# A change to a kernel

A Trainium2 kernel in Tile for eight cores. Each change is traced through the code before it is run; then its result is given, and at the end why.

## The inputs

From the reference program:

~~~python
kernel_name = 'mk_hybrid_d1_jaxref_r8_e00b52'
~~~

The reference program's inputs, by name, type and shape, before any split over the cores:

~~~text
L0_attn_a_x: bfloat16 [8, 512, 128]
L0_attn_a_w_qkv: bfloat16 [3072, 128]
L0_attn_a_w_fproj: bfloat16 [64, 32]
L0_attn_a_b_fproj: bfloat16 [64]
L0_attn_a_w_out: bfloat16 [128, 1024]
L0_attn_a_b_out: bfloat16 [128]
L0_attn_b_wq: bfloat16 [128, 128]
L0_attn_b_bq: bfloat16 [128]
L0_attn_b_wk: bfloat16 [128, 128]
L0_attn_b_bk: bfloat16 [128]
L0_attn_b_wv: bfloat16 [128, 128]
L0_attn_b_bv: bfloat16 [128]
L0_attn_b_wo: bfloat16 [128, 128]
L0_attn_b_bo: bfloat16 [128]
L0_ffn_w1: bfloat16 [512, 128]
L0_ffn_b1: bfloat16 [512]
L0_ffn_w2: bfloat16 [128, 512]
L0_ffn_b2: bfloat16 [128]
~~~

## The kernel

This version passes the check below. Parts that the changes do not touch are left out, as marked.

~~~python
import numpy as np
import ml_dtypes
from concourse import mybir
from concourse.libnrt import PhysicalAddress
from concourse.replica_groups import get_dma_mask_from_physical, logical_to_physical_core_id
BF = mybir.dt.bfloat16
F32 = mybir.dt.float32
ACT = mybir.ActivationFunctionType
ALU = mybir.AluOpType
AX = mybir.AxisListType
def input_shard_spec():
    return {"L0_attn_a_x": (("core_a", "core_b", "hbm"), None, None)}
C_ID, C_COS, C_SIN, C_FOUR, C_KM, C_VM, C_JM, C_M4, C_E0 = 0, 128, 640, 1152, 1664, 1728, 1856, 2112, 2116
C_VM2 = 2628
C_END = 2756
R_B1, R_BO, R_B2, R_BBO, R_BQ, R_BK, R_BV, R_END = 0, 512, 640, 768, 896, 1024, 1152, 1280
def _consts():
    c = np.zeros((128, C_END), np.float64)
    c[:, C_ID:C_ID + 128] = np.eye(128)
    freqs = (10000.0 ** (-np.arange(0, 64, 2, dtype=np.float32) / np.float32(64))).astype(np.float32)
    pos = np.arange(512).astype(np.float32)[:, None]
    ang = (pos * freqs).astype(np.float32)
# ... lines 23 to 38 left out
    for t in range(4):
        for h in range(16):
            for j in range(4):
                if j > t:
                    c[:, C_JM + t * 64 + h * 4 + j] = -1e30
    for h in range(16):
        for j in range(2):
            c[h * 2 + j, C_VM2 + h * 8:C_VM2 + h * 8 + 8] = 1.0
    c[0, C_E0:C_E0 + 512] = 1.0
    for p in range(128):
        c[p, C_M4 + (p // 8) % 4] = 1.0
    return c.astype(np.float32).astype(ml_dtypes.bfloat16)
def _routes(arm):
    first, node = arm.logical - arm.logical % 8, int(arm) // 128
    phys = [logical_to_physical_core_id(first + r, node) for r in range(8)]
    masks = {r: get_dma_mask_from_physical(phys[r], phys[0]) for r in range(1, 8)}
    return PhysicalAddress.from_phys(phys[0], node_id=node), masks
ORDER = """
gelu1 x10 bnu0 agu0 epu0 ceu0 pwu0 x11 b1 slu0 cb1 bnu1 wp tru0 ctu0 agu1 wp wp wp upf00 epu1 upf02 ceu1 pwu1 upf03
gef00 upf01 ds0 chA gef03 dn00 slu1 gef02 wo dn03 gef01 tru1 dn02 ctu1 wp dn01 upf11 upf12 x20 ds1 gef11 upf10 upf13
bnb0 gef12 dn11 gef13 agb0 wp dn12 gef10 epb0 wp dn13 ceb0 pwb0 exp wp dn10 x21 slb0 bnb1 wp wp wp wp trb0 m0 ctb0
agb1 cm0 wp wp q0 epb1 ceb1 pwb1 km0 v0 cq0 mk0 k0 ckm0 cv0 xm0 late ck0 kx0 wo vm0 slb1 is0 s01 vx0 mx0 si0 m1 trb1
mk1 ie0 s00 e01 ctb1 su0 q1 rc0 k1 cq1 e00 s11 cm1 ai0 xm1 mk3 km1 at0 vm1 mk2 e11 s10 ckm1 kx1 ck1 in0 cat0 e10 s31
vx1 ir0 is1 im0 v1 e31 mx1 s30 si1 cv1 bo0 in1 ie1 cbo0 e30 rb0 s21 ir1 su1 im1 x30 wp bo1 e21 rc1 s20 x3b0 cbo1 ai1
rb1 at1 e20 x31 in3 x3b1 bng0 fs0 ir3 cat1 im3 gelu2 agg0 in2 epg0 ceg0 pwg0 bo3 ir2 im2 cbo3 chB wp ws wp bo2 rb3
slg0 cbo2 cnt x33 ccnt ws wp rb2 x3b3 bng3 x32 agg3 wp wp trg0 x3b2 epg3 bad ceg3 pwg3 ctg0 bng2 wp wp wp upg01 agg2
upg03 epg2 upg00 slg3 geg01 pwg2 upg02 ceg2 trg3 geg03 ctg3 fd1 slg2 geg00 trg2 fd3 geg02 ctg2 fd0 fd2 yv ya
""".split()
ON_ACT = """cat1 cbo2 cbo3 ck0 ckm0 cm0 cq0 ctb0 ctg0 ctu0 cv0""".split()
def kernel(tc, ins, outs):
    nc = tc.nc
    out = outs[0]
    g = lambda n: ins["L0_" + n]
    PE, V, S, G = nc.tensor, nc.vector, nc.scalar, nc.gpsimd
    EN = mybir.EngineType
    ctab = nc.inline_tensor(_consts())
    with tc.sbuf_pool(name="w", bufs=1) as wp, tc.sbuf_pool(name="rot", bufs=3) as rp, \
            tc.sbuf_pool(name="pt", bufs=2) as ptp, tc.sbuf_pool(name="sm", bufs=4) as sp, \
            tc.psum_pool(name="ps", bufs=2) as pp:
        tiles = {}
        def T(shape, dt, name):
            if name not in tiles:
                tiles[name] = wp.tile(shape, dt, name=name)
            return tiles[name]
        table = [None, None]
        def load_table(name):
            if table[1] is None:
                table[0] = S.preload_act_table_set(name).ins
            else:
                with tc.issue_after(table[1]):
                    table[0] = S.preload_act_table_set(name).ins
        def act(*a, **k):
            if table[0] is None:
                table[1] = S.activation(*a, **k).ins
            else:
                with tc.issue_after(table[0]):
                    table[1] = S.activation(*a, **k).ins
        x = T([128, 4, 128], BF, "x")
        nc.sync.dma_start(out=x[:], in_=g("attn_a_x")[0].rearrange("(t p) e -> p t e", t=4))
        c = T([128, C_END], BF, "c")
        nc.scalar.dma_start(out=c[:, 0:128], in_=ctab[:, 0:128])
        wT = T([128, 3, 1024], BF, "wT")
        for i in range(3):
            nc.sync.dma_start_transpose(out=wT[:, i:i + 1], in_=g("attn_a_w_qkv")[1024 * i:1024 * i + 1024, :])
        wf = T([64, 32], BF, "wf")
        wfT = T([33, 2, 64], BF, "wfT")
# ... lines 105 to 109 left out
        load_table("natural_log_exp_and_others")
        nc.sync.dma_start(out=c[:, C_KM:C_END], in_=ctab[:, C_KM:C_END])
        woaT = T([128, 8, 128], BF, "woaT")
        wbT = T([128, 4, 128], BF, "wbT")
        w1 = T([128, 4, 128], BF, "w1")
        nc.sync.dma_start(out=w1[:], in_=g("ffn_w1").rearrange("(b p) e -> p b e", p=128))
        w2 = T([128, 512], BF, "w2")
        nc.sync.dma_start(out=w2[:], in_=g("ffn_w2")[:, :])
        for i, n in enumerate(("wq", "wk", "wv", "wo")):
            nc.sync.dma_start_transpose(out=wbT[:, i:i + 1], in_=g("attn_b_" + n)[:, :])
        nc.sync.dma_start_transpose(out=woaT[:], in_=g("attn_a_w_out")[:, :])
        zz = T([128, 512], BF, "zz")
        V.memset(zz[:], 0.0)
# ... lines 123 to 137 left out
        for n, o, w in (("ffn_b1", R_B1, 512), ("attn_a_b_out", R_BO, 128), ("ffn_b2", R_B2, 128), ("attn_b_bo", R_BBO, 128),
                        ("attn_b_bq", R_BQ, 128), ("attn_b_bk", R_BK, 128), ("attn_b_bv", R_BV, 128)):
            nc.sync.dma_start(out=rz[0:1, o:o + w], in_=g(n)[:].unsqueeze(0))
        e0 = c[:, C_E0:C_E0 + 512]
        ident = c[:, C_ID:C_ID + 128]
        cos, sin = c[:, C_COS:C_COS + 512], c[:, C_SIN:C_SIN + 512]
        def ps(tag, dt=F32):
            n = {"s": 2048, "p": 1024, "o": 1024}[tag] // (2 if dt == F32 else 1)
            return pp.tile([128, n], dt, name=tag, tag=tag)
        def stats(xt, cs):
            st = sp.tile([128, 4, 6], F32, name="st")
            for t in cs:
                V.bn_stats(out=st[:, t], in_=xt[:, t])
            return st
        def aggregate(st, cs):
            mv = sp.tile([128, 4, 2], F32, name="mv")
            for t in cs:
                V.bn_aggr(out=mv[:, t], in_=st[:, t])
            return mv
        def apply(xn, xt, mv, rs, cs):
            for t in cs:
                V.tensor_scalar(out=xn[:, t], in0=xt[:, t], scalar1=mv[:, t, 0:1], scalar2=rs[:, t:t + 1],
                                op0=ALU.subtract, op1=ALU.mult)
        def ln_stats(xt, cs):
            mv = aggregate(stats(xt, cs), cs)
            rs = sp.tile([128, 4], F32, name="rs")
            r2 = rs[:, cs[0]:cs[-1] + 1]
            V.tensor_scalar(out=r2, in0=mv[:, cs[0]:cs[-1] + 1, 1], scalar1=1e-5, scalar2=None, op0=ALU.add)
            G.tensor_tensor(out=r2, in0=r2, in1=half[:, 0:len(cs)], op=ALU.pow)
            return mv, rs
        def ln_center(xt, name, cs, mr):
            xc = T([128, 4, 128], BF, name + "c")
            for t in cs:
                V.tensor_scalar(out=xc[:, t], in0=xt[:, t], scalar1=mr[0][:, t, 0:1], scalar2=None, op0=ALU.subtract)
        def ln_scale(name, cs, mr):
            xc, xn = T([128, 4, 128], BF, name + "c"), T([128, 4, 128], BF, name + "n")
            for t in cs:
                V.tensor_scalar(out=xn[:, t], in0=xc[:, t], scalar1=mr[1][:, t:t + 1], scalar2=None, op0=ALU.mult)
        def ln_transpose(name, h, eng):
            xn, xT = T([128, 4, 128], BF, name + "n"), T([128, 512], BF, name + "T")
            pst = ps("o", BF)
            for i in range(2):
                PE.transpose(pst[:, i * 128:(i + 1) * 128], xn[:, 2 * h + i], ident)
            copy(eng, xT[:, 256 * h:256 * h + 256], pst[:, 0:256])
            return xT
        def copy(eng, o, i):
            if eng is S:
                S.copy(out=o, in_=i)
            else:
                eng.tensor_copy(out=o, in_=i)
# ... lines 188 to 190 left out
        xn1 = T([128, 4, 128], BF, "xn1")
        oa = T([128, 8, 4, 128], BF, "oa")
        rsum = T([128, 128], F32, "rsum")
        ri_all = rsum[:, 0:64].rearrange("p (h t e) -> p h t e", t=4, e=1)
        def warm(n, tag="s", cols=512):
            for i in range(n):
                pz = ps(tag)
                PE.matmul(pz[:, 0:cols], lhsT=zz[:, 0:128], rhs=zz[:, 0:cols], start=True, stop=True)
        def rotate_w(p, eng):
            f = slice(128 * p, 128 * p + 128)
            copy(eng, wR[:, :, f].rearrange("k j (h two i) -> k j h two i", h=2, two=2),
                 wT[:, 0:2, f].rearrange("k j (h i two) -> k j h two i", h=2, two=2)[:, :, :, ::-1, :])
        rope_t = {}
        both_cos = cos.unsqueeze(1).to_broadcast([128, 2, 512])
        both_sin = sin.unsqueeze(1).to_broadcast([128, 2, 512])
        def rope_tiles(p, names):
            d = rope_t.setdefault(p, {})
            for n in names:
                d[n] = rp.tile([128, 2, 512], BF, name=n)
            return d
        def rope_end(p, eng):
            d = rope_t[p]
            qk, t1, t2 = d["qk"], d["t1"], d["t2"]
            (G if p >= 3 else V).tensor_tensor(out=qk[:, 0], in0=t1[:, 0], in1=t2[:, 0], op=ALU.add)
            eng.tensor_tensor(out=qk[:, 1], in0=t1[:, 1], in1=t2[:, 1], op=ALU.add)
        def proj(p, j, tag="p"):
            d = rope_tiles(p, ("qk", "t1", "t2")) if j == 0 else rope_t[p]
            t1, t2 = d["t1"], d["t2"]
            w = (wT if j < 2 else wR)[:, j % 2, 128 * p:128 * p + 128]
            pq = ps(tag)
            PE.matmul(pq[:, 0:512], lhsT=w, rhs=xT[:], start=True, stop=True)
            if p == 0 and j >= 2:
                S.copy(out=t2[:, j % 2], in_=pq[:, 0:512])
                V.tensor_tensor(out=t2[:, j % 2], in0=t2[:, j % 2], in1=sin, op=ALU.mult)
            else:
                V.tensor_tensor(out=(t1 if j < 2 else t2)[:, j % 2], in0=pq[:, 0:512], in1=(cos if j < 2 else sin), op=ALU.mult)
            if j < 2 and not (p == 0 and j == 1):
                G.tensor_tensor(out=t1[:, j], in0=t1[:, j], in1=fT[:], op=ALU.add)
            if p == 0 and j == 2:
                V.tensor_tensor(out=t1[:, 1], in0=t1[:, 1], in1=fT[:], op=ALU.add)
            if j == 3:
                rope_end(p, V)
        queue = [nc.sync]
        def project(p, j):
            d = rope_tiles(p, ("qs", "rt")) if j == 0 else rope_t[p]
            pq = ps("p")
            PE.matmul(pq[:], lhsT=wT[:, j, 128 * p:128 * p + 128], rhs=xT[:], start=True, stop=True)
            V.tensor_copy(out=d["qs"][:, j], in_=pq[:])
            if j == 1:
                for h in range(2):
                    for two in range(2):
                        o = 64 * h + 32 * two
                        queue[0].dma_start(out=d["rt"][o:o + 32], in_=d["qs"][64 * h + 1 - two:64 * h + 64:2])
        def rope_cos(p):
            d = rope_tiles(p, ("t1",))
            V.tensor_tensor(out=d["t1"][:], in0=d["qs"][:], in1=both_cos, op=ALU.mult)
            G.dma_start(out=d["t1"][:], in_=fT[:].unsqueeze(1).to_broadcast([128, 2, 512]), accum_op=ALU.add)
        def rope_sin(p):
            d = rope_tiles(p, ("t2", "qk"))
            V.tensor_tensor(out=d["t2"][:], in0=d["rt"][:], in1=both_sin, op=ALU.mult)
            rope_end(p, G)
        pts, pos = {}, {}
        def scores(p, jt):
            if jt == 0:
                pts[p] = ptp.tile([128, 4, 2, 512], BF, name="pt")
            qk = rope_t[p]["qk"]
            pss = ps("s")
            for h in range(2):
                r = slice(h * 64, h * 64 + 64)
                PE.matmul(pss[:, h * 512:(h + 1) * 512], lhsT=qk[r, 1, jt * 128:(jt + 1) * 128],
                          rhs=qk[r, 0], start=True, stop=True)
            act(pts[p][:, jt].rearrange("p a b -> p (a b)"), pss[:], ACT.Exp, scale=0.125)
        scaling = []
        def attend_finish(hh):
            pov = pos[hh][:, 0:260].rearrange("p (i e) -> p i e", e=65)
            V.reciprocal(out=ri_all[:, hh], in_=pov[:, :, 64:65])
            scaling.append((hh, pov))
        def attend_scale():
            for hh, pov in scaling:
                V.tensor_tensor(out=oa[:, hh // 2, :, 64 * (hh % 2):64 * (hh % 2) + 64], in0=pov[:, :, 0:64],
                                in1=ri_all[:, hh].to_broadcast([128, 4, 64]), op=ALU.mult)
            del scaling[:]
        def attend(p, h, its):
            hh = 2 * p + h
            if its[0] == 0:
                pos[hh] = ps("o")
            po = pos[hh]
            for it in its:
                for jt in range(4):
                    PE.matmul(po[:, it * 65:it * 65 + 65], lhsT=pts[p][:, jt, h, it * 128:(it + 1) * 128],
                              rhs=va[:, jt, hh], start=jt == 0, stop=jt == 3)
            if its[-1] == 3:
                attend_finish(hh)
        def attend_by_key(p, jt):
            for h in range(2):
                hh = 2 * p + h
                if jt == 0:
                    pos[hh] = ps("o")
                for it in range(4):
                    PE.matmul(pos[hh][:, it * 65:it * 65 + 65], lhsT=pts[p][:, jt, h, it * 128:(it + 1) * 128],
                              rhs=va[:, jt, hh], start=jt == 0 and it == 0, stop=jt == 3, skip_group_check=True)
                if jt == 3:
                    attend_finish(hh)
        al1 = T([128, 4], F32, "al1")
        al2 = T([128, 1], F32, "al2")
        s1 = T([128, 512], BF, "s1")
        s2 = T([128, 512], BF, "s2")
        sa, sb = T([128, 512], BF, "sa"), T([128, 512], BF, "sb")
        w1T = T([128, 512], BF, "w1T")
        w2T = T([128, 512], BF, "w2T")
        m4x = T([128, 4, 128], BF, "m4x")
        perm = T([128, 4, 96], BF, "perm")
        def late_mask():
            G.memset(perm[:].rearrange("p a b -> p (a b)"), 0.0)
            G.tensor_copy(out=perm[:, :, 32:64], in_=ident.rearrange("p (q s) -> p s q", s=4))
            G.tensor_copy(out=m4x[:], in_=c[:, C_M4:C_M4 + 4].unsqueeze(2).to_broadcast([128, 4, 128]))
        def late_w1():
            w1f = w1[:].rearrange("p a b -> p (a b)")
            V.tensor_reduce(out=al1[:], in_=w1[:], axis=AX.X, op=ALU.add, apply_absolute_value=True)
            V.tensor_scalar(out=al1[:], in0=al1[:], scalar1=1.0 / 128, scalar2=None, op0=ALU.mult)
            V.tensor_scalar(out=sa[:], in0=w1f, scalar1=0.0, scalar2=None, op0=ALU.is_gt)
            V.tensor_scalar(out=sb[:], in0=w1f, scalar1=0.0, scalar2=None, op0=ALU.is_lt)
            G.tensor_tensor(out=s1[:], in0=sa[:], in1=sb[:], op=ALU.subtract)
        def scale_w1():
            for b in range(4):
                V.tensor_scalar(out=s1[:, b * 128:(b + 1) * 128], in0=s1[:, b * 128:(b + 1) * 128],
                                scalar1=al1[:, b:b + 1], scalar2=None, op0=ALU.mult)
        def transpose_w1():
            nc.sync.dma_start_transpose(out=w1T[:].rearrange("p (a b) -> p a b", b=128), in_=s1[:])
        def transpose_w2():
            nc.sync.dma_start_transpose(out=w2T[:].rearrange("p (a b) -> p a b", b=128), in_=s2[:])
        def late_w2():
            V.tensor_reduce(out=al2[:], in_=w2[:], axis=AX.X, op=ALU.add, apply_absolute_value=True)
            V.tensor_scalar(out=al2[:], in0=al2[:], scalar1=1.0 / 512, scalar2=None, op0=ALU.mult)
            V.tensor_scalar(out=sa[:], in0=w2[:], scalar1=0.0, scalar2=al2[:], op0=ALU.is_gt, op1=ALU.mult)
            V.tensor_scalar(out=sb[:], in0=w2[:], scalar1=0.0, scalar2=al2[:], op0=ALU.is_lt, op1=ALU.mult)
            G.tensor_tensor(out=s2[:], in0=sa[:], in1=sb[:], op=ALU.subtract)
        oT = T([128, 8, 4, 128], BF, "oT")
        def o_transposes(ps_, tag="p"):
            pw_ = ps(tag, BF)
            for i, p in enumerate(ps_):
                for t in range(4):
                    k = i * 4 + t
                    PE.transpose(pw_[:, k * 128:(k + 1) * 128], oa[:, p, t], ident)
            V.tensor_copy(out=oT[:, ps_[0]:ps_[0] + len(ps_)].rearrange("p a t b -> p (a t b)"), in_=pw_[:, 0:512 * len(ps_)])
        def o_transposed(p):
            nc.sync.dma_start_transpose(out=oT[:, p], in_=oa[:, p].rearrange("p t f -> p (t f)"))
        yacc = []
        def out_start():
            del yacc[:]
            for h in range(2):
                yacc.append(ps("p"))
                for i in range(2):
                    PE.matmul(yacc[h][:, i * 128:(i + 1) * 128], lhsT=e0[:, 0:128], rhs=rz[:, R_BO:R_BO + 128],
                              start=i == 0, stop=False, skip_group_check=True)
        def out_proj(p, ts=(0, 1, 2, 3)):
            for t in ts:
                PE.matmul(yacc[t // 2][:, (t % 2) * 128:(t % 2) * 128 + 128], lhsT=oT[:, p, t], rhs=woaT[:, p],
                          start=False, stop=p == 7, skip_group_check=True)
        def vproj(t):
            pv = ps("s")
            for n in range(2):
                PE.matmul(pv[:, n * 512:(n + 1) * 512], lhsT=xT[:, t * 128:(t + 1) * 128],
                          rhs=wT[:, 2, 512 * n:512 * n + 512], start=True, stop=True)
            S.copy(out=va[:, t, :, 0:64], in_=pv[:].rearrange("p (h d) -> p h d", d=64))
        fill = {
            0: [lambda: vproj(2), lambda: rotate_w(2, G)],
            1: [lambda: vproj(3)],
            9: [lambda: o_transposed(0)],
            13: [lambda: o_transposed(1)],
            17: [lambda: o_transposed(2)],
            18: [out_start],
            20: [lambda: out_proj(0)],
            21: [lambda: o_transposed(3), lambda: out_proj(1)],
            22: [lambda: out_proj(2), late_mask],
            23: [late_w1],
            25: [lambda: o_transposed(4), scale_w1, lambda: out_proj(3)],
            26: [transpose_w1, late_w2],
            27: [lambda: G.memset(every[:].rearrange("p h r e -> p (h r e)").bitcast(F32), 0.0)],
            28: [lambda: out_proj(4)],
            29: [lambda: o_transposed(5), transpose_w2],
            30: [lambda: o_transposed(6)],
        }
        for i in range(2):
            fill[i].insert(0, lambda j=i: proj(1, 2 + j))
        for i in range(4):
            fill.setdefault(2 + i, []).insert(0, lambda j=i: proj(2, j))
        for p in range(3, 8):
            for step, f in ((4 * p - 12, lambda p=p: project(p, 0)), (4 * p - 11, lambda p=p: project(p, 1)),
                            (4 * p - 10, lambda p=p: rope_cos(p)), (4 * p - 6, lambda p=p: rope_sin(p))):
                fill.setdefault(step, []).insert(0, f)
        ALL = {EN.PE, EN.DVE, EN.Activation, EN.Pool}
        with tc.manual_schedule(engines=ALL | {EN.SP}):
            warm(6)
            mv = aggregate(stats(x, range(4)), range(4))
            lv = sp.tile([128, 4], F32, name="lv")
            rs = sp.tile([128, 4], F32, name="rs")
# ... lines 388 to 393 left out
            rotate_w(0, S)
            warm(3)
            pst = ps("o", BF)
            for t in range(4):
# ... lines 398 to 402 left out
            rotate_w(1, G)
            proj(0, 0)
            proj(0, 1)
            proj(0, 2, "s")
            proj(0, 3, "s")
            vproj(0)
            proj(1, 0)
            vproj(1)
            proj(1, 1)
            for i in range(32):
                p, j = i // 4, i % 4
                scores(p, j)
                if 1 <= p < 7:
                    attend(p - 1, j // 2, ((0, 1), (2, 3))[j % 2])
                elif p == 7 and j < 2:
                    attend(6, j, (0, 1, 2, 3))
                elif p == 7:
                    attend_by_key(7, j - 2)
                for k, f in enumerate(fill.get(i, ())):
                    f()
                    if k == 0:
                        attend_scale()
                attend_scale()
            attend_by_key(7, 2)
            out_proj(5)
            attend_by_key(7, 3)
            out_proj(6)
            for h in range(2):
                ts = slice(2 * h, 2 * h + 2)
                for hh, pov in scaling:
                    V.tensor_tensor(out=oa[:, 7, ts, 64 * (hh % 2):64 * (hh % 2) + 64], in0=pov[:, ts, 0:64],
                                    in1=ri_all[:, hh, ts].to_broadcast([128, 2, 64]), op=ALU.mult)
            del scaling[:]
            for h in range(2):
                pw_ = ps("s", BF)
                for i in range(2):
                    PE.transpose(pw_[:, i * 128:(i + 1) * 128], oa[:, 7, 2 * h + i], ident)
                S.copy(out=oT[:, 7, 2 * h:2 * h + 2].rearrange("p t b -> p (t b)"), in_=pw_[:, 0:256])
            for h in range(2):
                out_proj(7, (2 * h, 2 * h + 1))
        b1c = T([128, 4], F32, "b1c")
        x1 = T([128, 4, 128], F32, "x1")
        x2 = T([128, 4, 128], F32, "x2")
        x3 = T([128, 4, 128], F32, "x3")
        x3b = T([128, 4, 128], BF, "x3b")
        y = T([64, 2, 512], BF, "y")
        hT = T([128, 4, 512], BF, "hT")
        def half_of(a, h):
            return a[:, 2 * h:2 * h + 2].rearrange("p t e -> p (t e)")
        def residual_a(h):
            V.tensor_tensor(out=half_of(x1, h), in0=yacc[h][:, 0:256], in1=half_of(x, h), op=ALU.add)
        def bias_columns():
            pb = ps("p")
            for b in range(4):
                PE.matmul(pb[:, b:b + 1], lhsT=rz[:, R_B1 + b * 128:R_B1 + (b + 1) * 128], rhs=e0[:, 0:1], start=True, stop=True)
            V.tensor_copy(out=b1c[:], in_=pb[:, 0:4])
        def ffn_up(nT, h, bs):
            cols = slice(256 * h, 256 * h + 256)
            for b in bs:
                ph = ps("s" if b % 2 else "p")
                PE.matmul(ph[:, 0:256], lhsT=w1T[:, b * 128:(b + 1) * 128], rhs=nT[:, cols], start=True, stop=True)
                act(hT[:, b, cols], ph[:, 0:256], ACT.Gelu_apprx_tanh, bias=b1c[:, b:b + 1])
        def down_start():
            py = ps("o")
            for i in range(2):
                PE.matmul(py[:, i * 128:(i + 1) * 128], lhsT=e0[:, 0:128], rhs=rz[:, R_B2:R_B2 + 128], start=i == 0, stop=False, skip_group_check=True)
            return py
        def down(py, h, b):
            for i in range(2):
                t = 2 * h + i
                PE.matmul(py[:, i * 128:(i + 1) * 128], lhsT=hT[:, b, t * 128:(t + 1) * 128], rhs=w2T[:, b * 128:(b + 1) * 128],
                          start=False, stop=b == 3, skip_group_check=True)
        def down_end(py, h):
            V.tensor_tensor(out=half_of(x2, h), in0=py[:, 0:256], in1=half_of(x1, h), op=ALU.add)
        def final_start(h):
            py = ps("o")
            for st in range(4):
                o = py[0:64, st * 128:(st + 1) * 128]
                PE.matmul(o, lhsT=e0[:, 0:64], rhs=rz[:, R_B2:R_B2 + 128], start=st == 0, stop=False, skip_group_check=True)
                for i in range(2):
                    PE.matmul(o, lhsT=perm[:, st, 32 - 32 * i:96 - 32 * i], rhs=x3b[:, 2 * h + i], start=False, stop=False, skip_group_check=True)
            return py
        def final(nT, h):
            ffn_up(nT, h, (0, 1, 2, 3))
            py = final_start(h)
            for b in range(4):
                final_down(py, h, b)
            V.tensor_copy(out=y[:, h, 0:256], in_=py[0:64, 0:256])
            S.copy(out=y[:, h, 256:512], in_=py[0:64, 256:512])
        def final_down(py, h, b):
            for st in range(4):
                PE.matmul(py[0:64, st * 128:(st + 1) * 128], lhsT=hT[:, b, 256 * h + st:256 * h + 256:4], rhs=w2T[:, b * 128:(b + 1) * 128],
                          start=False, stop=b == 3, skip_group_check=True)
        SC = 1.0 / float(np.sqrt(8.0))
# ... lines 497 to 500 left out
        def biased(o, lhsT, rhs, lb, rb):
            PE.matmul(o, lhsT=lhsT, rhs=rhs, start=True, stop=False)
            PE.matmul(o, lhsT=lb, rhs=rb, start=False, stop=True)
        def scores_b(ch, gg):
            cs = slice(ch * 128, (ch + 1) * 128)
            pss = ps("s")
            for i in range(2):
                r = slice(32 * (gg * 2 + i), 32 * (gg * 2 + i) + 32)
                PE.matmul(pss[:, i * 512:(i + 1) * 512], lhsT=kT[r, cs], rhs=qx[r, :, cs], start=True, stop=True)
            act(pbs[:, ch, gg * 8:gg * 8 + 8].rearrange("p h t -> p (h t)"), pss[:], ACT.Exp, scale=SC)
        def exact_scores_b(ch, gg):
# ... lines 512 to 516 left out
            ms = sp.tile([128, 8, 1], F32, name="ms")
            psv = pss[:].rearrange("p (h s) -> p h s", s=128)
            V.tensor_reduce(out=ms[:, :, 0], in_=psv, axis=AX.X, op=ALU.max)
            sf = sp.tile([128, 8, 128], F32, name="sf")
            V.tensor_tensor(out=sf[:], in0=psv, in1=ms[:].to_broadcast([128, 8, 128]), op=ALU.subtract)
            pe = sp.tile([128, 8, 128], BF, name="pe")
            act(pe[:], sf[:], ACT.Exp, scale=SC)
# ... lines 524 to 528 left out
        okb = T([128, 128], BF, "okb")
        cnt = T([1, 1], F32, "cnt")
        bad = T([1, 1], mybir.dt.int32, "bad")
        def check(cs):
            V.tensor_scalar(out=okc[:, cs], in0=rsum[:, cs], scalar1=1e-20, scalar2=1e20, op0=ALU.max, op1=ALU.min)
            V.tensor_tensor(out=okb[:, cs], in0=okc[:, cs], in1=rsum[:, cs], op=ALU.is_equal)
        xmb = T([128, 4], BF, "xmb")
# ... lines 536 to 540 left out
        def q_b(bT, h):
            cols = slice(256 * h, 256 * h + 256)
            pq = ps("p")
            biased(pq[:, 0:256], wbT[:, 0], bT[:, cols], rz[:, R_BQ:R_BQ + 128], e0[:, 0:256])
            return pq
        def k_b(bT, h, eng):
            cols = slice(256 * h, 256 * h + 256)
            pk = ps("p")
            biased(pk[:, 0:256], wbT[:, 1], bT[:, cols], rz[:, R_BK:R_BK + 128], e0[:, 0:256])
            copy(eng, kT[:, cols], pk[:, 0:256])
        def mask_q(ch, src):
            V.tensor_tensor(out=qx[:, :, 128 * ch:128 * ch + 128], in0=src.unsqueeze(1).to_broadcast([128, 4, 128]), in1=m4x[:], op=ALU.mult)
        def means_b(h):
            bn = T([128, 4, 128], BF, "bn")
            pv = ps("o")
            for i in range(2):
                PE.matmul(pv[:, i:1 + i], lhsT=bn[:, 2 * h + i], rhs=mean1[:], start=True, stop=True)
            V.tensor_copy(out=xmb[:, 2 * h:2 * h + 2], in_=pv[:, 0:2])
        def values_b(bT, h):
            pv = ps("o")
            for i in range(2):
                t = 2 * h + i
                biased(pv[:, i * 128:(i + 1) * 128], bT[:, t * 128:(t + 1) * 128], wbT[:, 2], e0[:, 0:128], rz[:, R_BV:R_BV + 128])
            V.tensor_copy(out=vb[:, 2 * h:2 * h + 2, :, 0:8], in_=pv[:, 0:256].rearrange("p (t h d) -> p t h d", h=16, d=8))
        def inter_means(h):
            d, J = inter[h], 2 * h + 2
            pm = ps("o")
            biased(pm[:, 0:J], wbT[:, 1], xmb[:, 0:J], rz[:, R_BK:R_BK + 128], e0[:, 0:J])
            G.tensor_copy(out=d["xm16"][:], in_=xmb[:, 0:J].unsqueeze(1).to_broadcast([128, 16, J]))
            V.tensor_copy(out=d["km"][:], in_=pm[:, 0:J])
            V.tensor_tensor(out=d["kmx"][:], in0=c[:, C_KM:C_KM + 64].rearrange("p (h j) -> p h j", j=4)[:, :, 0:J],
                            in1=d["km"][:].unsqueeze(1).to_broadcast([128, 16, J]), op=ALU.mult)
        def inter_scores(h):
            d, J = inter[h], 2 * h + 2
            pi = ps("p")
            for i in range(2):
                t = 2 * h + i
                o = pi[:, i * 16 * J:(i + 1) * 16 * J]
                mask = c[:, C_JM + 64 * t:C_JM + 64 * t + 64].rearrange("p (h j) -> p h j", j=4)[:, :, 0:J]
                biased(o, qT[:, t * 128:(t + 1) * 128], d["kmx"][:].rearrange("p h j -> p (h j)"), e0[:, 0:128], mask)
            psi = pi[:, 0:32 * J].rearrange("p (a j) -> p a j", j=J)
            V.tensor_reduce(out=d["mx"][:, :, 0], in_=psi, axis=AX.X, op=ALU.max)
            V.tensor_tensor(out=d["si"][:], in0=psi, in1=d["mx"][:].to_broadcast([128, 32, J]), op=ALU.subtract)
        def inter_values(h):
            d, J = inter[h], 2 * h + 2
            pm2 = ps("o")
            biased(pm2[0:16 * J, 0:128], d["xm16"][:].rearrange("p h j -> p (h j)"), wbT[:, 2], e0[:, 0:16 * J], rz[:, R_BV:R_BV + 128])
            cm = C_VM if h else C_VM2
            V.tensor_tensor(out=d["vmx"][:], in0=pm2[0:16 * J, 0:128], in1=c[0:16 * J, cm:cm + 128], op=ALU.mult)
        def inter_exp(h):
            sif = inter[h]["si"][:].rearrange("p a j -> p (a j)")
            act(sif, sif, ACT.Exp, scale=SC)
        def inter_weights(h):
            d, J = inter[h], 2 * h + 2
            V.tensor_reduce(out=d["su"][:, :, 0], in_=d["si"][:], axis=AX.X, op=ALU.add)
            V.reciprocal(out=d["su"][:], in_=d["su"][:])
            V.tensor_tensor(out=d["ai"][:].rearrange("p t (h j) -> p (t h) j", j=J), in0=d["si"][:],
                            in1=d["su"][:].to_broadcast([128, 32, J]), op=ALU.mult)
        def inter_transpose(h, eng):
            d, J = inter[h], 2 * h + 2
            pa = ps("p", BF)
            for i in range(2):
                PE.transpose(pa[0:16 * J, i * 128:(i + 1) * 128], d["ai"][:, i], ident)
            copy(eng, d["aT"][:], pa[0:16 * J, 0:256])
        def intra(t):
            po = ps("o")
            for h in range(16):
                PE.matmul(po[:, h * 9:h * 9 + 9], lhsT=pbs[:, t, h], rhs=vb[:, t, h], start=True, stop=True)
            pov = po[:, 0:144].rearrange("p (h e) -> p h e", e=9)
            rb = rsum[:, 64 + 16 * t:80 + 16 * t].unsqueeze(2)
            V.reciprocal(out=rb, in_=pov[:, :, 8:9])
            V.tensor_tensor(out=ob[:, t], in0=pov[:, :, 0:8], in1=rb.to_broadcast([128, 16, 8]), op=ALU.mult)
        obT = T([128, 4, 128], BF, "obT")
        def both(t, eng):
            pt_ = ps("p")
            PE.matmul(pt_[:, 0:128], lhsT=ob[:, t].rearrange("p h d -> p (h d)"), rhs=ident, start=True, stop=False)
            d = inter[t // 2]
            PE.matmul(pt_[:, 0:128], lhsT=d["vmx"][:], rhs=d["aT"][:, (t % 2) * 128:(t % 2) * 128 + 128], start=False, stop=True)
            copy(eng, obT[:, t], pt_[:, 0:128])
        def residual_b(t):
            py = ps("o")
            biased(py[:, 0:128], obT[:, t], wbT[:, 3], e0[:, 0:128], rz[:, R_BBO:R_BBO + 128])
            V.tensor_tensor(out=x3[:, t], in0=py[:, 0:128], in1=x2[:, t], op=ALU.add)
            G.tensor_copy(out=x3b[:, t], in_=x3[:, t])
        def middle(exact):
            tasks = {}
            tl = {}
            def add(name, eng, dur, deps, fn, alloc=None, frees=()):
                tasks[name] = fn
            def cp(name, dep, n, out, in_, two=False):
                on_act = name in ON_ACT
                dur = 51 + 0.833 * n if on_act else 65 + (0.52 if two else 1.04) * n
                add(name, "ACT" if on_act else "DVE", dur, [dep], lambda: copy(S if on_act else V, out, in_()), frees=[dep])
            sc = exact_scores_b if exact else None
            def ln(n, xt, cs, deps, tag):
                k = n + tag
                st, mv, rs = sp.tile([128, 4, 6], F32, name="st"), sp.tile([128, 4, 2], F32, name="mv"), sp.tile([128, 4], F32, name="rs")
# ... lines 638 to 640 left out
                def bn():
                    for t in cs:
                        V.bn_stats(out=st[:, t], in_=xt[:, t])
                def ag():
                    for t in cs:
                        V.bn_aggr(out=mv[:, t], in_=st[:, t])
                def ce():
                    for t in cs:
                        V.tensor_scalar(out=xc[:, t], in0=xt[:, t], scalar1=mv[:, t, 0:1], scalar2=None, op0=ALU.subtract)
                def sl():
                    for t in cs:
                        V.tensor_scalar(out=xn[:, t], in0=xc[:, t], scalar1=rs[:, t:t + 1], scalar2=None, op0=ALU.mult)
                def tr():
                    tl[k] = ps("o", BF)
                    for i, t in enumerate(cs):
                        PE.transpose(tl[k][:, i * 128:(i + 1) * 128], xn[:, t], ident)
# ... lines 657 to 666 left out
            def ups(w, nT, h, deps, gelu_dep):
                cols = slice(256 * h, 256 * h + 256)
                for b in range(4):
                    k, tag = "%s%d%d" % (w, h, b), "sp"[b % 2]
                    def up(b=b, k=k, tag=tag):
                        tl[k] = ps(tag)
                        PE.matmul(tl[k][:, 0:256], lhsT=w1T[:, b * 128:(b + 1) * 128], rhs=nT[:, cols], start=True, stop=True)
                    add("up" + k, "PE", 213, deps, up, alloc=tag)
                    add("ge" + k, "ACT", 358, ["up" + k] + gelu_dep, lambda b=b, k=k: act(
                        hT[:, b, cols], tl[k][:, 0:256], ACT.Gelu_apprx_tanh, bias=b1c[:, b:b + 1]), frees=["up" + k])
# ... lines 677 to 680 left out
            def b1_start():
                tl["b1"] = ps("p")
                for b in range(4):
                    PE.matmul(tl["b1"][:, b:b + 1], lhsT=rz[:, R_B1 + b * 128:R_B1 + (b + 1) * 128], rhs=e0[:, 0:1], start=True, stop=True)
# ... lines 685 to 689 left out
                def ds(h=h):
                    tl["d%d" % h] = down_start()
# ... lines 692 to 698 left out
            for h in range(2):
                hs = str(h)
                bt = ln("b", x2, (2 * h, 2 * h + 1), ["x2" + hs], hs)
                def kp(h=h):
                    tl["k%d" % h] = ps("p")
                    biased(tl["k%d" % h][:, 0:256], wbT[:, 1], bT[:, 256 * h:256 * h + 256], rz[:, R_BK:R_BK + 128], e0[:, 0:256])
                def qp(h=h):
                    tl["q%d" % h] = ps("p")
                    biased(tl["q%d" % h][:, 0:256], wbT[:, 0], bT[:, 256 * h:256 * h + 256], rz[:, R_BQ:R_BQ + 128], e0[:, 0:256])
                def vp(h=h):
                    tl["v%d" % h] = ps("o")
                    for i in range(2):
                        t = 2 * h + i
                        biased(tl["v%d" % h][:, i * 128:(i + 1) * 128], bT[:, t * 128:(t + 1) * 128], wbT[:, 2], e0[:, 0:128], rz[:, R_BV:R_BV + 128])
                def mp(h=h):
                    tl["m%d" % h] = ps("o")
                    for i in range(2):
                        PE.matmul(tl["m%d" % h][:, i:1 + i], lhsT=T([128, 4, 128], BF, "bn")[:, 2 * h + i], rhs=mean1[:], start=True, stop=True)
# ... lines 717 to 729 left out
                for t in (2 * h, 2 * h + 1):
                    for gg in range(2):
# ... lines 732 to 735 left out
                        def sb_(t=t, gg=gg, k=k):
                            tl["s" + k] = ps("s")
                            cs = slice(t * 128, (t + 1) * 128)
                            for i in range(2):
                                r = slice(32 * (gg * 2 + i), 32 * (gg * 2 + i) + 32)
                                PE.matmul(tl["s" + k][:, i * 512:(i + 1) * 512], lhsT=kT[r, cs], rhs=qx[r, :, cs], start=True, stop=True)
                        add("s" + k, "PE", 430, ["ck" + hs, "mk%d" % t], sb_, alloc="s")
                        add("e" + k, "ACT", 904, ["s" + k, "exp"], lambda t=t, gg=gg, k=k: act(
                            pbs[:, t, gg * 8:gg * 8 + 8].rearrange("p h t -> p (h t)"), tl["s" + k][:], ACT.Exp, scale=SC), frees=["s" + k])
            if not exact:
                add("late", "Pool", 30, ["pwb1"], lambda: G.memset(every[:, 1, 7, 511:512], 0.0))
            for h in range(2):
                d, J, hs, ms = inter[h], 2 * h + 2, str(h), ["cm%d" % i for i in range(h + 1)]
                w = 132 + 70 * h
                def kmp(h=h, J=J):
                    tl["km%d" % h] = ps("o")
                    biased(tl["km%d" % h][:, 0:J], wbT[:, 1], xmb[:, 0:J], rz[:, R_BK:R_BK + 128], e0[:, 0:J])
                def isc(h=h, J=J, d=d):
                    tl["is%d" % h] = ps("p")
                    for i in range(2):
                        t = 2 * h + i
                        mask = c[:, C_JM + 64 * t:C_JM + 64 * t + 64].rearrange("p (h j) -> p h j", j=4)[:, :, 0:J]
                        biased(tl["is%d" % h][:, i * 16 * J:(i + 1) * 16 * J], qT[:, t * 128:(t + 1) * 128], d["kmx"][:].rearrange("p h j -> p (h j)"), e0[:, 0:128], mask)
                def psi(h=h, J=J):
                    return tl["is%d" % h][:, 0:32 * J].rearrange("p (a j) -> p a j", j=J)
                def vmp(h=h, J=J, d=d):
                    tl["vm%d" % h] = ps("o")
                    biased(tl["vm%d" % h][0:16 * J, 0:128], d["xm16"][:].rearrange("p h j -> p (h j)"), wbT[:, 2], e0[:, 0:16 * J], rz[:, R_BV:R_BV + 128])
                def atp(h=h, J=J, d=d):
                    tl["at%d" % h] = ps("p", BF)
                    for i in range(2):
                        PE.transpose(tl["at%d" % h][0:16 * J, i * 128:(i + 1) * 128], d["ai"][:, i], ident)
# ... lines 768 to 776 left out
                add("si" + hs, "DVE", w, ["mx" + hs], lambda d=d, psi=psi, J=J: V.tensor_tensor(
                    out=d["si"][:], in0=psi(), in1=d["mx"][:].to_broadcast([128, 32, J]), op=ALU.subtract), frees=["is" + hs])
                add("ie" + hs, "ACT", 150 + 50 * h, ["si" + hs, "exp"], lambda h=h: inter_exp(h))
                add("su" + hs, "DVE", w, ["ie" + hs], lambda d=d: V.tensor_reduce(out=d["su"][:, :, 0], in_=d["si"][:], axis=AX.X, op=ALU.add))
                add("rc" + hs, "DVE", 269, ["su" + hs], lambda d=d: V.reciprocal(out=d["su"][:], in_=d["su"][:]))
# ... lines 782 to 786 left out
                add("vx" + hs, "DVE", 202, ["vm" + hs], lambda d=d, J=J, h=h, cmask=cmask: V.tensor_tensor(
                    out=d["vmx"][:], in0=tl["vm%d" % h][0:16 * J, 0:128], in1=c[0:16 * J, cmask:cmask + 128], op=ALU.mult), frees=["vm" + hs])
            add("gelu2", "ACT", 1283, ["e%d%d" % (t, gg) for t in range(4) for gg in range(2)] + ["ie0", "ie1"],
                lambda: load_table("gelu_apprx_tanh_and_others"))
            for t in range(4):
                ts, h = str(t), t // 2
                rb = rsum[:, 64 + 16 * t:80 + 16 * t].unsqueeze(2)
                def pov(t=t):
                    return tl["in%d" % t][:, 0:144].rearrange("p (h e) -> p h e", e=9)
                def inp(t=t):
                    tl["in%d" % t] = ps("o")
                    for hd in range(16):
                        PE.matmul(tl["in%d" % t][:, hd * 9:hd * 9 + 9], lhsT=pbs[:, t, hd], rhs=vb[:, t, hd], start=True, stop=True)
                def bop(t=t, d=inter[h]):
                    tl["bo%d" % t] = ps("p")
                    o = tl["bo%d" % t][:, 0:128]
                    PE.matmul(o, lhsT=ob[:, t].rearrange("p h d -> p (h d)"), rhs=ident, start=True, stop=False)
                    PE.matmul(o, lhsT=d["vmx"][:], rhs=d["aT"][:, (t % 2) * 128:(t % 2) * 128 + 128], start=False, stop=True)
                def rbp(t=t):
                    tl["rb%d" % t] = ps("o")
                    biased(tl["rb%d" % t][:, 0:128], obT[:, t], wbT[:, 3], e0[:, 0:128], rz[:, R_BBO:R_BBO + 128])
# ... lines 808 to 815 left out
                add("x3b" + ts, "Pool", 230, ["x3" + ts], lambda t=t: G.tensor_copy(out=x3b[:, t], in_=x3[:, t]))
            add("chB", "DVE", 364, ["ir%d" % t for t in range(4)], lambda: check(slice(64, 128)))
            def cntp():
                tl["cnt"] = ps("p")
                PE.matmul(tl["cnt"][0:1, 0:128], lhsT=ones[:], rhs=okb[:], start=True, stop=True)
            add("cnt", "PE", 107, ["chA", "chB"], cntp, alloc="p")
            add("ccnt", "DVE", 198, ["cnt"], lambda: V.tensor_reduce(out=cnt[:], in_=tl["cnt"][0:1, 0:128], axis=AX.X, op=ALU.add), frees=["cnt"])
            add("bad", "DVE", 69, ["ccnt"], lambda: V.tensor_scalar(out=bad[:], in0=cnt[:], scalar1=float(128 * 128), scalar2=None, op0=ALU.is_lt))
            gT = T([128, 512], BF, "gT")
            g0 = ln("g", x3, (0, 1), ["x30", "x31"], "0")
            g1 = [ln("g", x3, (t,), ["x3%d" % t], str(t)) for t in (2, 3)]
            def fs(h):
                tl["y%d" % h] = final_start(h)
            add("fs0", "PE", 1200, ["x3b0", "x3b1"], lambda: fs(0), alloc="o")
            ups("g", gT, 0, [g0], ["gelu2"])
            for b in range(4):
                add("fd%d" % b, "PE", 428, ["geg0%d" % b, "fs0"], lambda b=b: final_down(tl["y0"], 0, b))
            add("yv", "DVE", 331, ["fd%d" % b for b in range(4)], lambda: V.tensor_copy(out=y[:, 0, 0:256], in_=tl["y0"][0:64, 0:256]), frees=["fs0"])
            add("ya", "ACT", 264, ["fd%d" % b for b in range(4)], lambda: S.copy(out=y[:, 0, 256:512], in_=tl["y0"][0:64, 256:512]), frees=["fs0"])
            for n in list(tasks) if exact else ORDER:
                if n in tasks:
                    tasks[n]()
                else:
                    warm(1, n[1], 256)
            return gT
        with tc.manual_schedule(engines=ALL):
            nT = middle(False)
        flag = nc.values_load(bad[0:1, 0:1], engines=(EN.PE, EN.DVE, EN.Activation, EN.Pool, EN.SP), min_val=0, max_val=1)
        def send(cc, h):
            for arm in tc.SwitchCoreId([EN.Pool], n=128):
                rank = arm.logical % 8
                to, masks = _routes(arm)
                if rank:
                    cc.remote_dma(every[:, h, rank], y[:, h], remote_sem=cc.sems[h],
                                  pid=to.pnc, routing_id=to.rid, dma_engine_mask=masks[rank])
                else:
# ... lines 852 to 856 left out
        with tc.collective(replica_groups=[list(range(8))], shared_outs=[every[:]], sems=2) as cc:
            table[0] = table[1] = None
            with tc.If(flag < 1, preferred_fallthrough_block=True) as fast:
                send(cc, 0)
                final(nT, 1)
            table[0] = table[1] = None
            with fast.Else():
                table[1] = None
                load_table("natural_log_exp_and_others")
                queue[0] = S
                for p in range(8):
                    if p < 3:
# ... lines 869 to 875 left out
                    pts[p] = ptp.tile([128, 4, 2, 512], BF, name="pt")
                    qk = rope_t[p]["qk"]
                    for h in range(2):
                        r = slice(h * 64, h * 64 + 64)
                        for it in range(4):
                            pss = ps("s")
                            PE.matmul(pss[:, 0:512], lhsT=qk[r, 0, it * 128:(it + 1) * 128], rhs=qk[r, 1], start=True, stop=True)
                            ms = sp.tile([128, 1], F32, name="ma")
                            V.tensor_reduce(out=ms[:], in_=pss[:, 0:512], axis=AX.X, op=ALU.max)
                            V.tensor_scalar(out=ms[:], in0=ms[:], scalar1=-0.125, scalar2=None, op0=ALU.mult)
                            pe = sp.tile([128, 4, 128], BF, name="pa")
                            act(pe[:].rearrange("p a b -> p (a b)"), pss[:, 0:512], ACT.Exp, scale=0.125, bias=ms[:])
# ... lines 888 to 892 left out
                        attend(p, h, (0, 1, 2, 3))
                    attend_scale()
                    o_transposes([p])
                out_start()
                for p in range(8):
                    out_proj(p)
                nT = middle(True)
                send(cc, 0)
                final(nT, 1)
            table[0] = table[1] = None
            send(cc, 1)
            for h in range(2):
                nc.sync.dma_start(out=out[1:8, 256 * h:256 * h + 256].rearrange("r (q s) e -> q r (s e)", s=4), in_=every[:, h, 1:8])
            nc.scalar.dma_start(out=out[0].rearrange("(h q s) e -> q h (s e)", h=2, s=4), in_=y[:])
~~~

## The check

Each version is built for the chip and then run in the instruction-level simulator with its race detector on. The run must end, and the outputs must be finite and agree with the reference within bounds. A version can fail by a data race, a semaphore race, a deadlock, NaN or inf, wrong values, a read of memory that it has not written, or a refusal by the build. The simulator fills memory that was never written with NaN and refuses most reads of bytes that still belong to an earlier tile. Tile gives a tile its slot at its first write; tiles of one tag take their slots in the order in which the code first writes them, while other ready work may be reordered; a deadlock over slots is found when the kernel is built. The race detector takes semaphore waits and drains, with what follows from them, as order. Queue order serves between TensorE's matmuls and transposes, except in the row-tile case below; on another engine it does not order a compute instruction's write after an earlier compute instruction's read, whatever the distance. It also counts as data races, when nothing orders them, two engines on one PSUM bank and 32-partition quadrant, reads included; two matmuls from different row tiles of one tiling mode into one bank and quadrant; and two Pool instructions in which different Q7 cores both read or both write the same 16 partitions, the cores being counted from each operand's start partition. A wait on an engine's compute instruction covers its earlier compute instructions. Most reads of SBUF or PSUM bytes last written under another tensor's name are refused, padding included.

## Change 1, to the kernel above

~~~diff
--- before.py
+++ after.py
@@ -54,15 +54,16 @@
     masks = {r: get_dma_mask_from_physical(phys[r], phys[0]) for r in range(1, 8)}
     return PhysicalAddress.from_phys(phys[0], node_id=node), masks
 ORDER = """
-gelu1 x10 bnu0 agu0 epu0 ceu0 pwu0 x11 b1 slu0 cb1 bnu1 wp tru0 ctu0 agu1 wp wp wp upf00 epu1 upf02 ceu1 pwu1 upf03
-gef00 upf01 ds0 chA gef03 dn00 slu1 gef02 wo dn03 gef01 tru1 dn02 ctu1 wp dn01 upf11 upf12 x20 ds1 gef11 upf10 upf13
-bnb0 gef12 dn11 gef13 agb0 wp dn12 gef10 epb0 wp dn13 ceb0 pwb0 exp wp dn10 x21 slb0 bnb1 wp wp wp wp trb0 m0 ctb0
-agb1 cm0 wp wp q0 epb1 ceb1 pwb1 km0 v0 cq0 mk0 k0 ckm0 cv0 xm0 late ck0 kx0 wo vm0 slb1 is0 s01 vx0 mx0 si0 m1 trb1
-mk1 ie0 s00 e01 ctb1 su0 q1 rc0 k1 cq1 e00 s11 cm1 ai0 xm1 mk3 km1 at0 vm1 mk2 e11 s10 ckm1 kx1 ck1 in0 cat0 e10 s31
-vx1 ir0 is1 im0 v1 e31 mx1 s30 si1 cv1 bo0 in1 ie1 cbo0 e30 rb0 s21 ir1 su1 im1 x30 wp bo1 e21 rc1 s20 x3b0 cbo1 ai1
-rb1 at1 e20 x31 in3 x3b1 bng0 fs0 ir3 cat1 im3 gelu2 agg0 in2 epg0 ceg0 pwg0 bo3 ir2 im2 cbo3 chB wp ws wp bo2 rb3
-slg0 cbo2 cnt x33 ccnt ws wp rb2 x3b3 bng3 x32 agg3 wp wp trg0 x3b2 epg3 bad ceg3 pwg3 ctg0 bng2 wp wp wp upg01 agg2
-upg03 epg2 upg00 slg3 geg01 pwg2 upg02 ceg2 trg3 geg03 ctg3 fd1 slg2 geg00 trg2 fd3 geg02 ctg2 fd0 fd2 yv ya
+gelu1 x10 bnu0 agu0 epu0 ceu0 pwu0 x11 b1 slu0 bnu1 wp wo wo wp tru0 ctu0 cb1 agu1 wp wo ws wp wo ws wp upf02 epu1
+ceu1 upf03 pwu1 upf01 gef02 upf00 chA ds0 gef03 wo dn02 slu1 gef01 wo ws dn03 tru1 gef00 dn01 ctu1 wp wp upf11 dn00
+upf12 gef11 upf13 x20 upf10 ds1 gef12 dn11 bnb0 gef13 wp wo dn12 gef10 agb0 wp wo dn13 exp epb0 ceb0 pwb0 wp wp dn10
+x21 slb0 bnb1 wp wp wo wp wp wo wp wp wo wp wp wo m0 trb0 cm0 ctb0 agb1 wp wp ws km0 xm0 ckm0 epb1 wp wp ws q0 pwb1
+kx0 ceb1 k0 cq0 v0 mk0 ck0 late vm0 cv0 is0 slb1 s01 mk1 trb1 mx0 s11 e01 ctb1 si0 vx0 q1 k1 ie0 cq1 s00 e11 su0 v1
+rc0 m1 mk2 e00 wp s10 cv1 cm1 ai0 km1 xm1 ck1 at0 e10 vm1 ckm1 s20 kx1 vx1 mk3 is1 in0 e20 mx1 s31 si1 cat0 ir0 in1
+ie1 e31 im0 s30 su1 ir1 bo0 im1 e30 wp wo bo1 cbo0 s21 rc1 cbo1 rb0 ai1 rb1 e21 x30 at1 x31 wp in3 x3b0 x3b1 bng0 cat1
+ir3 wp wo in2 gelu2 agg0 im3 ceg0 wp wp bo3 fs0 ir2 im2 cbo3 chB bo2 rb3 epg0 cbo2 cnt pwg0 x33 ccnt ws ws wp ws rb2
+bng3 x3b3 x32 slg0 x3b2 bng2 wp wp ws wp wp ws wp wp wo trg0 agg3 bad ctg0 epg3 agg2 pwg3 epg2 ceg3 wp wp ws wp wp ws
+wp upg03 ceg2 upg02 pwg2 upg00 geg03 slg3 upg01 trg3 geg02 ctg3 fd3 slg2 geg00 trg2 fd2 geg01 ctg2 fd0 fd1 yv ya
 """.split()
 ON_ACT = """cat1 cbo2 cbo3 ck0 ckm0 cm0 cq0 ctb0 ctg0 ctu0 cv0""".split()
 def kernel(tc, ins, outs):
@@ -240,7 +241,8 @@
                 for h in range(2):
                     for two in range(2):
                         o = 64 * h + 32 * two
-                        queue[0].dma_start(out=d["rt"][o:o + 32], in_=d["qs"][64 * h + 1 - two:64 * h + 64:2])
+                        queue[0].dma_start(out=d["rt"][o:o + 32].rearrange("p j t -> p (j t)"),
+                                           in_=d["qs"][64 * h + 1 - two:64 * h + 64:2].rearrange("p j t -> p (j t)"))
         def rope_cos(p):
             d = rope_tiles(p, ("t1",))
             V.tensor_tensor(out=d["t1"][:], in0=d["qs"][:], in1=both_cos, op=ALU.mult)
@@ -310,7 +312,7 @@
             V.tensor_scalar(out=al1[:], in0=al1[:], scalar1=1.0 / 128, scalar2=None, op0=ALU.mult)
             V.tensor_scalar(out=sa[:], in0=w1f, scalar1=0.0, scalar2=None, op0=ALU.is_gt)
             V.tensor_scalar(out=sb[:], in0=w1f, scalar1=0.0, scalar2=None, op0=ALU.is_lt)
-            G.tensor_tensor(out=s1[:], in0=sa[:], in1=sb[:], op=ALU.subtract)
+            V.tensor_tensor(out=s1[:], in0=sa[:], in1=sb[:], op=ALU.subtract)
         def scale_w1():
             for b in range(4):
                 V.tensor_scalar(out=s1[:, b * 128:(b + 1) * 128], in0=s1[:, b * 128:(b + 1) * 128],
@@ -324,7 +326,7 @@
             V.tensor_scalar(out=al2[:], in0=al2[:], scalar1=1.0 / 512, scalar2=None, op0=ALU.mult)
             V.tensor_scalar(out=sa[:], in0=w2[:], scalar1=0.0, scalar2=al2[:], op0=ALU.is_gt, op1=ALU.mult)
             V.tensor_scalar(out=sb[:], in0=w2[:], scalar1=0.0, scalar2=al2[:], op0=ALU.is_lt, op1=ALU.mult)
-            G.tensor_tensor(out=s2[:], in0=sa[:], in1=sb[:], op=ALU.subtract)
+            V.tensor_tensor(out=s2[:], in0=sa[:], in1=sb[:], op=ALU.subtract)
         oT = T([128, 8, 4, 128], BF, "oT")
         def o_transposes(ps_, tag="p"):
             pw_ = ps(tag, BF)
@@ -333,8 +335,8 @@
                     k = i * 4 + t
                     PE.transpose(pw_[:, k * 128:(k + 1) * 128], oa[:, p, t], ident)
             V.tensor_copy(out=oT[:, ps_[0]:ps_[0] + len(ps_)].rearrange("p a t b -> p (a t b)"), in_=pw_[:, 0:512 * len(ps_)])
-        def o_transposed(p):
-            nc.sync.dma_start_transpose(out=oT[:, p], in_=oa[:, p].rearrange("p t f -> p (t f)"))
+        def o_transposed(p, n=2):
+            nc.sync.dma_start_transpose(out=oT[:, p:p + n].rearrange("p k t f -> p (k t) f"), in_=oa[:, p:p + n].rearrange("p k t f -> p (k t f)"))
         yacc = []
         def out_start():
             del yacc[:]
@@ -356,20 +358,19 @@
         fill = {
             0: [lambda: vproj(2), lambda: rotate_w(2, G)],
             1: [lambda: vproj(3)],
-            9: [lambda: o_transposed(0)],
-            13: [lambda: o_transposed(1)],
-            17: [lambda: o_transposed(2)],
+            13: [lambda: o_transposed(0)],
             18: [out_start],
-            20: [lambda: out_proj(0)],
-            21: [lambda: o_transposed(3), lambda: out_proj(1)],
-            22: [lambda: out_proj(2), late_mask],
+            19: [lambda: out_proj(0)],
+            20: [lambda: out_proj(1)],
+            21: [lambda: o_transposed(2)],
+            22: [late_mask],
             23: [late_w1],
-            25: [lambda: o_transposed(4), scale_w1, lambda: out_proj(3)],
-            26: [transpose_w1, late_w2],
+            24: [scale_w1, transpose_w1],
+            25: [lambda: out_proj(2), late_w2],
+            26: [transpose_w2, lambda: out_proj(3)],
             27: [lambda: G.memset(every[:].rearrange("p h r e -> p (h r e)").bitcast(F32), 0.0)],
-            28: [lambda: out_proj(4)],
-            29: [lambda: o_transposed(5), transpose_w2],
-            30: [lambda: o_transposed(6)],
+            28: [lambda: None, lambda: o_transposed(4)],
+            30: [lambda: None, lambda: o_transposed(6, 1)],
         }
         for i in range(2):
             fill[i].insert(0, lambda j=i: proj(1, 2 + j))
@@ -412,32 +413,36 @@
             for i in range(32):
                 p, j = i // 4, i % 4
                 scores(p, j)
+                todo = list(fill.get(i, ()))
+                if todo:
+                    todo.pop(0)()
+                attend_scale()
                 if 1 <= p < 7:
                     attend(p - 1, j // 2, ((0, 1), (2, 3))[j % 2])
                 elif p == 7 and j < 2:
                     attend(6, j, (0, 1, 2, 3))
                 elif p == 7:
+                    attend_scale()
                     attend_by_key(7, j - 2)
-                for k, f in enumerate(fill.get(i, ())):
+                for f in todo:
                     f()
-                    if k == 0:
-                        attend_scale()
-                attend_scale()
             attend_by_key(7, 2)
+            out_proj(4)
             out_proj(5)
             attend_by_key(7, 3)
-            out_proj(6)
             for h in range(2):
                 ts = slice(2 * h, 2 * h + 2)
                 for hh, pov in scaling:
                     V.tensor_tensor(out=oa[:, 7, ts, 64 * (hh % 2):64 * (hh % 2) + 64], in0=pov[:, ts, 0:64],
                                     in1=ri_all[:, hh, ts].to_broadcast([128, 2, 64]), op=ALU.mult)
+            warm(4, "s", 256)
             del scaling[:]
             for h in range(2):
                 pw_ = ps("s", BF)
                 for i in range(2):
                     PE.transpose(pw_[:, i * 128:(i + 1) * 128], oa[:, 7, 2 * h + i], ident)
                 S.copy(out=oT[:, 7, 2 * h:2 * h + 2].rearrange("p t b -> p (t b)"), in_=pw_[:, 0:256])
+            out_proj(6)
             for h in range(2):
                 out_proj(7, (2 * h, 2 * h + 1))
         b1c = T([128, 4], F32, "b1c")
@@ -836,7 +841,7 @@
                 if n in tasks:
                     tasks[n]()
                 else:
-                    warm(1, n[1], 256)
+                    warm(1, n[1], 128)
             return gT
         with tc.manual_schedule(engines=ALL):
             nT = middle(False)
~~~

### Trace

1. The diff, hunk by hunk.
 - `ORDER`: a new issue order for `middle(False)`, with more `wp`/`wo`/`ws` fillers (PSUM tags p, o, s, two slots each).
 - `project`: the four `rt` DMAs get both sides flattened from [32, 2, 512] to [32, 1024].
 - `late_w1`, `late_w2`: the subtract into `s1`/`s2` moves from Pool to Vector.
 - `o_transposed(p, n=2)`: one transposing DMA covers n heads-pairs of `oa` into `oT`.
 - `fill`: new steps for the transposes, `out_proj`, `scale_w1`, `transpose_w1`, `late_w2`, `transpose_w2`.
 - Main loop: the first fill entry and `attend_scale` now precede `attend`. In the tail, `out_proj(4)` is added, `out_proj(6)` moves and `warm(4, "s", 256)` is added.
 - Fillers in `middle` write 128 columns instead of 256.

2. `rt` DMAs. For h=0, two=0 the source is `qs[1:64:2]`, 32 partitions, and the destination is `rt[0:32]`. For h=1, two=1 it is `qs[64:128:2]` into `rt[96:128]`. The tiles are [128, 2, 512] and contiguous, so `(j t)` is one run of 1024 bf16. Partitions still come from dim 0 alone, which is what the Trainium skill asks under "DMA: Bandwidth & Descriptors". The same bytes move.

3. Subtract on Vector. `sa`, `sb`, `s1`, `s2` are SBUF bf16 tiles starting at partition 0, so both inputs share a quadrant. The values are 0, 1 or `al2`, one side always 0, so the result is the same. Writers come before readers: `late_w1` at 23, `scale_w1` then `transpose_w1` at 24; `late_w2` at 25, `transpose_w2` at 26. `late_w2` rewrites `sa`/`sb` after `s1` has consumed them.

4. Transpose shape. For p=0, n=2 the output `oT[:, 0:2]` becomes [128, 8, 128] and the input `oa[:, 0:2]` becomes [128, 1024]. Block k*4+t goes to `oT[:, k, t]`, which is how `out_proj` indexes it. Dims k, t and f are adjacent in both tiles. `woaT` already uses the 8-block output. The dtype is 2-byte, the destination is SBUF, and 128 partitions is a multiple of 16. All transposes in this schedule are on `nc.sync`, hence one stream.

5. Does a transpose read part of `oa` not yet written? `attend(p-1, ...)` finishes h=0 at j=1 and h=1 at j=3; scaling follows on the next step.
 - `o_transposed(0)` at 13 needs heads 0 to 3. Head 3 finishes at 11 and is scaled at 12.
 - `o_transposed(2)` at 21 is the only entry, so it is popped before that step's scale. Head 7 finishes at 19 and is scaled at 20, early enough.
 - `o_transposed(4)` at 28: head 11 finishes at 27 and is scaled at 28. The placeholder `lambda: None` is popped first, then the scale runs, then the transpose.
 - `o_transposed(6, 1)` at 30: head 13 finishes at 29 and is scaled at 30, again behind a placeholder.
 Nothing is read early.

6. `out_proj` order. `out_start` is at 18; its list is `rope_cos(7)`, `rope_sin(6)`, `out_start`. The last `project` is at 17, so both p slots can go to `yacc`. Then come 0 at 19, 1 at 20 (`oT` from 13), 2 at 25, 3 at 26 (from 21), 4 and 5 after the loop (from 28), 6 after the last transposes (from 30), and 7 last. Each p occurs once, always with `start=False`, so the sums are complete.

7. Tag o in the main loop. At j=2, h=0 is scaled before `attend` takes a tile for h=1. At i=30 `attend_by_key(7, 0)` takes two tiles; head 12 was scaled at 29 and head 13 at 30, before it. The list `scaling` at the tail then holds only heads 14 and 15. `pts` has 2 slots: `pts[7]` at 28 needs `pts[5]`, last read at 27. No more o tiles are held at once than before.

8. Tail filler. `warm(4, "s", 256)` needs s slots freed by the exps of scores (7,2) and (7,3), which depend on no later matmul.

9. `ORDER`, first part. Are slots given in rotation? In the passing order `ds0`, `wo`, `tru1` come before `dn01`. Rotation would make `tru1` wait for `x20`, which needs `dn01`, so a free slot is taken. Now by tag:
 - p: `b1` is held while `wp` fillers use the other slot; `cb1` depends only on `b1`, and precedes every `gef`.
 - `upf02`(s), `upf03`(p), `upf01`(p), `upf00`(s): each pair fits. The `ws` after `gef01` has the slot freed by `gef02`, while `upf00` stays live.
 - o: `ds0` is live, and `wo`, `wo`, `tru1` pass through the other slot. `ds1` lives until `x21`, the fillers using the slot freed by `x20`.
 - `dn02 dn03 dn01 dn00` each follow their `gef`; `exp` follows `gef10`, the last gelu.

10. `ORDER`, middle part.
 - `m0`, `trb0` take both o slots; `cm0` frees one for `km0`. `m0` before `trb0` is sound, since both read `bn` after `slb0`.
 - o: `v0`, `vm0`, then `trb1` in the slot freed by `cv0`; `v1` after `ctb1`; `km1` after `cv1`; `vm1` after `cm1`.
 - p: `q0`, `k0`, `is0` (after `cq0`), `q1` (after `ck0`), `k1` (after `si0`); the `wp` before `s10` uses `q1`'s slot, freed by `cq1`. `at0` and `is1` fit, with `ck1` earlier on Vector.
 - s: `s01`, `s11`, `e01`, `s00`, `e11`, `e00`, `s10`, `e10`, `s20`, `e20`, `s31`, `e31`, `s30`, `e30`, `s21`, `e21`: at most two live, and every `mk` and `ck` precedes its user.
 - `bo0`, `wp`, `bo1`: the filler and `bo1` share the slot that `bo0` does not hold.

11. `ORDER`, last part. `in3` and `in2` hold both o slots; `im3` comes before `fs0`, `im2` before `rb3`, `x33` before `rb2`, and `x32` before the `wo` ahead of `trg0`. `fs0` keeps one slot to the end, and `trg0`, `trg3`, `trg2` pass one at a time with `ctg0`, `ctg3`, `ctg2` between. `chB` follows `ir2`, the last `ir`; `cnt` follows `chB`. `gelu2` follows all eight e tasks, `ie0` and `ie1`. `epg0` before `pwg0` before `slg0` holds. The names of the old list all recur once; none is lost to a filler.

12. Could a `ws` followed by `s01` be a row-tile conflict? The filler is a full-height matmul and `s01` uses 32-row tiles: different tiling modes, while the counted race is between row tiles of one mode. `bop(0)` already issues a 128-row then a 32-row matmul (`vmx` has 16*2 rows) into one bank, and the two halves of `s01` go to separate banks. That suspicion falls.

13. Left out: parts of `ln`, the `add` calls for `dn`, `cq` and similar, `send`. They are unchanged, and their dependencies are taken from the printed reads.

14. Weighing. No step found a fault. The riskiest new access is the two-wide transpose at step 28, which reads `oa[:, 5]`; it is closed by `lambda: None` being popped before `attend_scale()`. The next risk is a slot cycle from the fillers, which the counts in steps 9 to 11 rule out. The forecast is a pass.

Verdict before the run: it passes the check (chance of passing: 89 in 100).

### Result

The version passed the check.

## Why change 1 passed

A near version read memory that it had not written, or went out of bounds:

~~~text
concourse.bass_interp.WorkerFailure: Worker process crashed during simulation: 1 (exit code 1), 2 (exit code 1), 3 (exit code 1), 4 (exit code 1), 5 (exit code 1), 6 (exit code 1), 7 (exit code 1), 8 (exit code 1)
Worker 1 raised RuntimeError: Attempt to read data for sbuf tensor oa_166 (id: 28) accessed memory that's partially uninitialized
(The other workers' errors are in this exception's `raised`, and on stderr.)
~~~

From that version to this one:

~~~diff
--- before.py
+++ after.py
@@ -370,6 +370,6 @@
             26: [transpose_w2, lambda: out_proj(3)],
             27: [lambda: G.memset(every[:].rearrange("p h r e -> p (h r e)").bitcast(F32), 0.0)],
-            28: [lambda: o_transposed(4)],
-            30: [lambda: o_transposed(6, 1)],
+            28: [lambda: None, lambda: o_transposed(4)],
+            30: [lambda: None, lambda: o_transposed(6, 1)],
         }
         for i in range(2):
~~~

The tightest place is the two-wide transpose at step 28. `o_transposed(4)` reads `oa[:, 4:6]`, heads 8 to 11. Head 11 is finished at step 27 by `attend(5, 1, (2, 3))`, but `attend_finish` writes nothing to `oa`: it takes the reciprocal and appends the head to `scaling`. Its columns, `oa[:, 5, :, 64:128]`, are first written by the `attend_scale()` of step 28.

The new loop runs `todo.pop(0)()` ahead of that call. No `project` or rope entry is inserted at 28 or 30 (the last one is at 22), so `lambda: None` takes the popped place and the transpose runs after the scaling. The same holds at 30, where head 13, finished at 29, fills the second half of `oa[:, 6]`.

The near version had `28: [lambda: o_transposed(4)]` and `30: [lambda: o_transposed(6, 1)]`. There the transpose was traced before the write, so no dependency could make it wait. The message names `oa_166` as "partially uninitialized". It does not name the instruction; likely it is the step 28 transpose, the first to read too early, with head 11's half missing.

The deciding rule is program order in the printed loop, together with the check's refusal of never-written bytes. At 21 a lone `o_transposed(2)` needs no placeholder, because head 7 was scaled at 20. What a chip would return for the near version is not run.

The trace in hindsight. The forecast was right. Step 5 decided it: it placed head 11 at 27 and its scaling at 28, head 13 at 29 and 30, and saw both placeholders popped first. Step 14 named the access at which the near version most likely failed (the message does not name the instruction), and one of the two lines that differ. Step 13 leans on left-out `add` calls, so the filler and slot counts of steps 9 to 11 rest partly on unseen task bodies. The pass settles the doubts about a slot cycle in the new `ORDER`, the flattened `rt` DMAs, the wider transposes, and the filler ahead of `s01` in the detector's eyes. It says nothing about those on a chip, which is not run.

To carry over. When a loop is reordered so that the first entry of a work list runs ahead of a deferred write, find for each step which entry is really first, and compare the step that writes the last slice with the step that reads it.
